# A change to a kernel

A Trainium2 kernel in raw Bass. Each change is traced through the code before it is run; then its result is given, and at the end why.

## The inputs

From the reference program:

~~~python
kernel_name = 'mk_sandwich_d2_jaxref_r8_a6b464'
~~~

The reference program's inputs, by name, type and shape:

~~~text
L0_attn_x: float32 [8, 256, 256]
L0_attn_Wq: float32 [256, 256]
L0_attn_Wk: float32 [256, 256]
L0_attn_Wv: float32 [256, 256]
L0_attn_Wo: float32 [256, 256]
L0_ffn_Wr: float32 [64, 256]
L0_ffn_router_bias: float32 [64]
L0_ffn_affinity: float32 [64, 4]
L0_ffn_te_W1: float32 [128, 256]
L0_ffn_te_b1: float32 [128]
L0_ffn_te_W2: float32 [4, 128]
L0_ffn_te_b2: float32 [4]
L0_ffn_Wg: float32 [64, 256, 64]
L0_ffn_Wu: float32 [64, 256, 64]
L0_ffn_Wd: float32 [64, 64, 256]
L0_ffn_Sg: float32 [2, 256, 256]
L0_ffn_Su: float32 [2, 256, 256]
L0_ffn_Sd: float32 [2, 256, 256]
L1_attn_Wq: float32 [128, 256]
L1_attn_Wk: float32 [128, 256]
L1_attn_Wv: float32 [256, 256]
L1_attn_Wog: float32 [256, 256]
L1_attn_Wig: float32 [8, 256]
L1_attn_big: float32 [8]
L1_attn_Wfg: float32 [8, 256]
L1_attn_bfg: float32 [8]
L1_attn_gamma: float32 [8, 32]
L1_attn_Wout: float32 [256, 256]
L1_ffn_w_gate: float32 [256, 1024]
L1_ffn_w_up: float32 [256, 1024]
L1_ffn_w_down: float32 [1024, 256]
~~~

## The kernel

This version passes the check below. Parts that the changes do not touch are left out, as marked.

~~~python
from contextlib import ExitStack
import numpy as np
import concourse.bass as bass
from concourse import mybir
ALU = mybir.AluOpType
ACT = mybir.ActivationFunctionType
AXX = mybir.AxisListType.X
F32 = mybir.dt.float32
F32R = mybir.dt.float32r
BF16 = mybir.dt.bfloat16
F16 = mybir.dt.float16
U32 = mybir.dt.uint32
P = 128
NB, T, D = 8, 256, 256
NT = NB * T // P
KC = D // P
# ... lines 17 to 20 left out
H1, QK1, DV1 = 8, 16, 32
E, FE, TOPK, ND = 64, 64, 4, 4
# ... lines 23 to 31 left out
BW = 2 * KC * P + D
NI = 8
STEPS = NUNIT * NI
CAP = 15.0
# ... lines 36 to 44 left out
def build(nc, io, out):
    ctx = ExitStack()
    with ctx:
        def sb(name, shape, dt=F32):
            return ctx.enter_context(nc.sbuf_tensor(name, shape, dt))
        def sem(name):
            return ctx.enter_context(nc.semaphore(name))
        SS = ctx.enter_context(nc.psum_tensor("S", [P, 2048], F32))
        S = [SS[:, i * 512:(i + 1) * 512] for i in range(4)]
        TT = ctx.enter_context(nc.psum_tensor("T", [P, 1024], F32))
        ZO = ctx.enter_context(nc.psum_tensor("ZO", [P, 1024], F32))
        T0, T1, Z, O = TT[:, 0:512], TT[:, 512:1024], ZO[:, 0:512], ZO[:, 512:1024]
        x_sb = sb("x_sb", [P, NT, D])
        xr = sb("xr", [P, 2, KC, NB * T], F32R)
        ident = sb("ident", [P, P])
# ... lines 60 to 69 left out
        negm = sb("negm", [P, 1])
# ... lines 71 to 74 left out
        eye1 = sb("eye1", [P, H1])
        iota = sb("iota", [P, P])
        mhalf = sb("mhalf", [P, 16])
# ... lines 78 to 84 left out
            def view(shape, dt=F32):
                n = int(np.prod(shape[1:]))
                words = n if dt in (F32, U32) else (n + 1) // 2
                v = arena[0:shape[0], at[0]:at[0] + words]
                at[0] += words
                assert at[0] * 4 <= nbytes, (name, at[0] * 4)
                if dt != F32:
                    v = v.bitcast(dt)
                if len(shape) == 3:
                    v = v.rearrange("p (a b) -> p a b", b=shape[2])
                if len(shape) == 4:
                    v = v.rearrange("p (a b c) -> p a b c", b=shape[2], c=shape[3])
                return v
# ... lines 98 to 100 left out
        view, rewind = views("attn_w", 29 * 1024)
# ... lines 102 to 121 left out
        marks, mark = (view([P, E, NT], F16) for _ in range(2))
# ... lines 123 to 127 left out
        tallies = [view([P, 512], BF16) for _ in range(2)]
# ... lines 129 to 131 left out
        wq1 = view([P, KC, 256])
        wk1 = view([P, KC, 256])
        wv1 = view([P, KC, D])
        wog1 = view([P, KC, D])
        wo1 = view([P, KC, D])
        gam = view([P, KC])
        wgates = view([P, KC, 32 + H1])
        big = view([H1, 1])
# ... lines 140 to 145 stand in the diff
        hp = parts[:, NSH * 2 * BW:NSH * 2 * BW + 4096].rearrange("p (m k t) -> p m k t", m=4, k=2)
        sel1 = parts[:, NI * 2 * BW + 2048:NI * 2 * BW + 3072].rearrange("p (h t) -> p h t", h=H1)
        gA = parts[:, NI * 2 * BW + 3072:NI * 2 * BW + 3072 + T]
# ... lines 149 to 157 left out
        q1, k1 = (qk_at[:, 4096 + i * 1024:4096 + (i + 1) * 1024].rearrange("p (k g t) -> p k g t", k=2, g=2)
# ... lines 159 to 169 left out
        view, rewind = views("work", 42 * 1024)
        xn = view([P, 2, D])
        xnT = view([P, KC, T])
        tmp = view([P, 2, D])
        vpad = [view([P, 2, H0, 2 * HD0]) for _ in range(2)]
        pt = [view([P, 2, 384]) for _ in range(6)]
# ... lines 176 to 180 left out
        sgl = [view([P, 512]) for _ in range(2)]
        hf = [view([P, 512]) for _ in range(2)]
# ... lines 183 to 189 left out
        row_hi = view([P, NT, TOPK], F16)
        row_lo = view([P, NT, TOPK], F16)
        at_lo, at_hi = ([view([P, 4, XB * TOPK], F16).rearrange("p i (x k) -> p i x k", k=TOPK) for _ in range(2)]
                        for _ in range(2))
# ... lines 194 to 198 left out
        shst = [view([P, 512]) for _ in range(2)]
# ... lines 200 to 220 left out
        v1 = view([P, 2, H1, DV1 + 1])
        eo = view([P, 2, D])
        gi = view([H1, T])
        gf = view([H1, T])
        gls = view([H1, T])
        gF = view([H1, T])
        gm = view([H1, T])
        gAf = view([H1, T])
        gG = view([H1, T])
# ... lines 230 to 243 stand in the diff
        late3 = view([P, TOPK, D])
        early3 = xn_all[:, 10:10 + TOPK, :]
        sum3 = xn_all[:, 10 + TOPK:12 + TOPK, :]
# ... lines 247 to 256 left out
        names = """x_in x_more w_qk w_a w_te w_raw0 w_raw1 w_raw2 w_raw3 w_ffn w_c pool_c const_done
# ... lines 258 to 260 left out
            t_mm t_vec t_act r_sub r_exp r_hot r_mask r_tot r_used r_ebc r_ebT r_eb r_w
            f_g f_u f_sg f_h f_hh f_hl f_wh f_wl f_blk f_rows
# ... lines 263 to 269 stand in the diff
        xnd = nc.dram_tensor("xnd", (NT * P, D), F32, kind="Internal").ap()
        yd = nc.dram_tensor("yd", (XB * P, D), F32, kind="Internal").ap()
# ... lines 272 to 278 left out
        def hold(eng, name):
            eng.sem_inc(s[name], 1)
# ... lines 281 to 289 left out
            return w.rearrange("p c (n e) -> p (c n) e", e=HD0)
        def twice(w):
# ... lines 292 to 297 stand in the diff
            return ap.to_broadcast(shape)
        @block.sync
        def _(sp):
# ... lines 301 to 312 left out
            for dst, name in ((wq1, "wq1"), (wk1, "wk1"), (wv1, "wv1"), (wog1, "wog1"), (wo1, "wo1"),
                              (wgates, "wgates"), (big, "big"), (bfg, "bfg")):
                sp.dma_start(dst, io[name]).then_inc(s["w_c"], 16)
            sp.dma_start(gam, io["gam"]).then_inc(s["w_c"], 16)
# ... lines 317 to 362 left out
        def _(pool):
            ch = Chain(pool, s["pool_c"])
            def ln_event(event, cp):
                pool.wait_ge(s["ln_mv"], event + 1)
                cp(pool.tensor_scalar(veps[:], mv[:, :, 1], LN_EPS, None, ALU.add))
                pool.tensor_tensor(rstd[:], veps[:], mhalf[:, 0:2], ALU.pow).then_inc(s["ln_rs"], 1)
# ... lines 369 to 480 left out
            def head_event(b, cp):
                pool.wait_ge(s["c_hv"], b + 1)
                cp(pool.tensor_tensor(hv, hv, den.rearrange("p t h -> p (t h)"), ALU.add))
                cp(pool.tensor_scalar(hv, hv, 1.0 / DV1, None, ALU.mult))
                pool.tensor_tensor(hv, hv, mhalf[:], ALU.pow).then_inc(s["c_hr"], 1)
# ... lines 486 to 491 left out
            pool.memset(ones1, 1.0).then_inc(s["c_ones"], 1)
# ... lines 493 to 526 left out
            for i in range(STEPS + 4):
                u, n = divmod(i, NI)
                if i >= 4:
                    k = i - 4
                    pool.wait_ge(s["d_hh"], k + 1)
                    pool.tensor_tensor(hsp[:, 1, k % 4, :], hb[:, k % 8, :], hsp[:, 0, k % 4, :],
                                       ALU.subtract).then_inc(s["d_hl"], 1)
# ... lines 534 to 542 left out
        def _(act):
            def input_copy(b):
                act.wait_ge(s["a_xt"], b + 1)
                act.activation(xn_p[:, 0], halves(O), ACT.Copy).then_inc(s["a_xtc"], 1)
            def query_copies(b, g):
                act.wait_ge(s["a_qk"], 4 * b + g + 1)
                act.activation(qh0, O[:, 0:T], ACT.Copy)
                act.activation(kh0[:, b % 2, g, :], O[:, T:2 * T], ACT.Copy).then_inc(s["a_q"], 1)
            def maxima_copy(b):
                act.wait_ge(s["a_nmt"], b + 1)
                act.activation(nmh, Z[:, 0:T], ACT.Copy).then_inc(s["a_nmh"], 1)
# ... lines 554 to 561 left out
            def output_copy(b, c):
                act.wait_ge(s["a_zn"], 2 * b + c + 1)
                act.activation(z_p[:, 0, c, :], zf, ACT.Copy).then_inc(s["a_ztc"], 1)
            def next_input_copies(b):
# ... lines 566 to 568 left out
                act.activation(xn2T, halves(O), ACT.Copy).then_inc(s["a_x2c"], 1)
                act.activation(xr[:, 0, :, b * T:(b + 1) * T], halves(O), ACT.Copy).then_inc(s["a_xall"], 1)
# ... lines 571 to 592 left out
            for w, wp, scale in ((wq0, wq_p, 0.25), (wk0, wk_p, 1.0)):
                act.activation(head_pairs(wp[:, 0]), twice(w), ACT.Copy, scale=scale).then_inc(s["a_wh"], 1)
            def high_weights(j):
                act.wait_ge(s[f"w_raw{j}"], 16)
                act.activation(wpart[:, j, 0, :], raw[:, j, :], ACT.Copy).then_inc(s["f_wh"], 1)
            for i in range(-2, NB + 2):
                attention(i)
                if i == -2:
                    act.wait_ge(s["w_a"], 48)
                    for w, wp in ((wv0, wv_p), (wo0, wo_p)):
                        act.activation(wp[:, 0], w, ACT.Copy).then_inc(s["a_wh"], 1)
# ... lines 604 to 609 left out
            act.activation(h1T[:], S[3][:, 0:NB], ACT.Gelu, bias=te_b1[:, 0:1], scale=1.0 / T).then_inc(s["t_act"], 1)
            high_weights(NSH - 1)
            def hidden_unit(n):
# ... lines 613 to 616 left out
                if n == 0:
                    act.wait_ge(s["t_vec"], 1)
                    act.activation(td[:], tl[:], ACT.Exp).then_inc(s["t_act"], 1)
                act.wait_ge(s["f_h"], n + 1)
                act.activation(hp[:, n % 4, 0, :], hf[n % 2], ACT.Copy).then_inc(s["f_hh"], 1)
            def shared_rows(q):
                act.wait_ge(s["f_blk"], q + 1)
                for k in (2 * q, 2 * q + 1):
                    if k >= 2:
                        act.wait_ge(s[f"sh_o{k % 2}"], 16 * (k // 2))
                    act.activation(shst[k % 2], (T0, T1, Z, O)[k % 4], ACT.Copy).then_inc(s["f_rows"], 1)
            def masks_by_tile():
                act.wait_ge(s["r_mask"], 1)
                act.activation(maskt, maskb.rearrange("p e i -> p i e"), ACT.Copy).then_inc(s["r_mask"], 1)
            def token_marks(c):
                act.wait_ge(s["r_hot"], 2 * c + 1)
                for i in range(4):
                    last = act.activation(at_hi[c % 2][:, i].rearrange("p x k -> p (x k)"),
                                          at_hi[c % 2][:, i].rearrange("p x k -> p (x k)"), ACT.Copy,
                                          scale=rowid[:, 4 * c + i, 0:1])
# ... lines 637 to 648 left out
            def expert_inputs(i):
# ... lines 650 to 652 left out
                act.activation(xT[:, i % 2], S[i % 2][:].rearrange("p (b c t) -> p b c t", b=2, c=KC), ACT.Copy
# ... lines 654 to 660 left out
            act.activation(comb, lg, ACT.Exp).then_inc(s["r_exp"], 1)
# ... lines 662 to 676 left out
            def input_copy1(b):
                act.wait_ge(s["c_xt"], b + 1)
                act.activation(xnT, halves(T1), ACT.Copy).then_inc(s["c_xtc"], 1)
            def gate_functions(b):
# ... lines 681 to 694 stand in the diff
                               S[2][:].rearrange("p (h e) -> p h e", e=DV1), ACT.Copy).then_inc(s["c_v"], 1)
# ... lines 696 to 703 stand in the diff
                act.wait_ge(s["c_ol"], b + 1)
                act.activation(eo, og, ACT.Exp, scale=-1.0).then_inc(s["c_eo"], 1)
# ... lines 706 to 712 stand in the diff
                act.activation(xr[:, 0, :, bass.ds(b * T, T)], halves(T0), ACT.Copy).then_inc(s["c_xhi"], 1)
            def last_high_weights(n):
                act.wait_ge(s["w_ffn"], 16 * (n // RING + 1))
                act.activation(lastw[:, n, 0, :], raw[:, n % RING, :], ACT.Copy).then_inc(s["f_wh"], 1)
            def mlstm(b, first, last):
                for h in range(H1):
# ... lines 719 to 746 stand in the diff
            projections_out(0)
            mlstm(0, True, False)
# ... lines 749 to 761 left out
            def high_hidden(i):
# ... lines 763 to 765 left out
                act.activation(hsp[:, 0, i % 4, :], hb[:, i % 8, :], ACT.Copy).then_inc(s["d_hh"], 1)
            silu(0)
            for i in range(STEPS + 3):
# ... lines 769 to 772 left out
                if i == 2:
                    head_rows_copy(NB)
# ... lines 775 to 781 left out
        def _(pe):
            def transposes(src, bank):
                for t in range(2):
                    for c in range(KC):
                        last = pe.transpose(bank[:, c * T + t * P:c * T + (t + 1) * P], src[:, t, c * P:(c + 1) * P],
# ... lines 787 to 890 left out
            def values(b, c):
# ... lines 892 to 980 left out
            def task_rows():
                pe.wait_ge(s["t_vec"], 2)
                pe.transpose(S[3][0:ND, 0:NB], td[:], ident[0:NB, 0:NB]).then_inc(s["t_mm"], 1)
# ... lines 984 to 1005 left out
            def block_table():
                pe.wait_ge(s["r_ebc"], 1)
                pe.wait_ge(s["r_used"], 3)
                pe.transpose(S[3][0:1, 0:XB], ebcol, ident[:]).then_inc(s["r_ebT"], 1)
# ... lines 1010 to 1132 left out
                if n >= AHEAD + 2:
                    down_unit(n - 2)
            down_unit(NQ * NJ - 2)
# ... lines 1136 to 1141 stand in the diff
            def gates(b):
                pe.wait_ge(s["c_xtc"], b + 1)
                for c in range(KC):
                    last = pe.matmul(T1[0:32 + H1, 0:T], wgates[:, c, :], xnT[:, c, :], start=(c == 0),
                                     stop=(c == KC - 1))
                last.then_inc(s["c_gt"], 1)
            def projections(b):
                for t in range(2):
# ... lines 1150 to 1182 stand in the diff
                            g, p0 = h // 4, 32 * (h % 4)
                            q, k = q1[p0:p0 + 2 * QK1, 1, g, :], k1[p0:p0 + 2 * QK1, i, g, :]
                            last = pe.matmul(S[h % 2][:, 256 * t:(384 if t else 256)], k[:, t * P:(t + 1) * P], q[:, t * P:T],
                                             start=(i == 0), stop=(i == 1), skip_group_check=True)
                            if t and i:
                                last.then_inc(s["c_sc"], 1)
            def values1(b, h):
                pe.wait_ge(s["c_w"], b * H1 + h + 1)
                o = h * (DV1 + 1)
                w = wt[h % 4]
                pe.matmul(Z[:, o:o + 33], w[:, 0:128], v1[:, 0, h, :], start=True, stop=True)
                pe.matmul(O[:, o:o + 33], w[:, 128:256], v1[:, 0, h, :], start=True, stop=False)
                return pe.matmul(O[:, o:o + 33], w[:, 256:384], v1[:, 1, h, :], start=False, stop=True)
            def final_input_transposes(b):
                pe.wait_ge(s["c_xn4"], b + 1)
                transposes(xn4, T0).then_inc(s["c_x4t"], 1)
            def hidden(i):
# ... lines 1200 to 1202 left out
                tok = slice(u * 512, (u + 1) * 512)
                gate_up(S[i % 2], 0, lastw[:, n], tok).then_inc(s["d_g"], 1)
                if i >= 2:
# ... lines 1206 to 1234 stand in the diff
                    hidden(0)
                    hidden(1)
            def head_rows(n):
                pe.wait_ge(s["c_ho"], n)
                pe.wait_ge(s["c_xall"], n)
                transposes(hn, T0).then_inc(s["c_hoT"], 1)
            def output_rows(n):
                pe.wait_ge(s["c_hoTc"], n)
                for t in range(2):
                    last = project(T0[:, t * D:(t + 1) * D], hT, wo1, t)
                last.then_inc(s["c_y"], 1)
# ... lines 1246 to 1252 stand in the diff
            mlstm(NB - 1, False, True)
            def down2(i):
# ... lines 1255 to 1261 stand in the diff
                    pe.wait_ge(s["d_x"], u - 1)
                rows_down((u + 1) % 2, lambda k: hsp[:, k, n % 4, :], lambda k: lastw[:, n, k, 2 * KC * P:BW],
                          n == 0, n == NI - 1).then_inc(s["d_dn"], 1)
# ... lines 1265 to 1276 left out
        def _(dve):
# ... lines 1278 to 1280 left out
            def ln_moments(srcs, ch):
                for t, src in enumerate(srcs):
                    last = dve.bn_stats(st[:, t, :], src)
# ... lines 1284 to 1287 left out
            def ln_apply(dsts, srcs):
                for t, (dst, src) in enumerate(zip(dsts, srcs)):
                    last = dve.tensor_scalar(dst, src, mv[:, t, 0:1], rstd[:, t:t + 1], ALU.subtract, ALU.mult)
# ... lines 1291 to 1309 left out
            def input_low(b):
                dve.wait_ge(s["a_xtc"], b + 1)
                dve.tensor_tensor(xn_p[:, 1], halves(O), xn_p[:, 0], ALU.subtract).then_inc(s["a_xtl"], 1)
# ... lines 1313 to 1324 left out
            def maxima(b, u):
                h = 2 * (u ^ 1)
                pair = (SS[:, 0:1024], TT[:])[u % 2].rearrange("p (r x) -> p r x", r=2)
# ... lines 1328 to 1331 left out
            def spread_maxima(b):
                dve.wait_ge(s["a_mx"], 8 * b + 8)
                dve.tensor_copy(nmx[:, :, H0:P].rearrange("p t (n h) -> p t n h", h=H0),
                                bc(nmx[:, :, 0:H0].unsqueeze(2), [P, 2, 7, H0])).then_inc(s["a_nmx"], 1)
            def maxima_low(b):
                dve.wait_ge(s["a_nmh"], b + 1)
                dve.scalar_tensor_tensor(nm0, nmh, negm[:, 0:1], Z[:, 0:T], ALU.mult, ALU.add).then_inc(s["a_nm"], 1)
            def normalise(b, c):
                dve.wait_ge(s["a_pv"], 2 * b + c + 1)
                ch(dve.reciprocal(rinv, Z[:, T:2 * T]))
                dve.tensor_tensor(zf, rinv, Z[:, 0:T], ALU.mult).then_inc(s["a_zn"], 1)
            def output_low(b, c):
                dve.wait_ge(s["a_ztc"], 2 * b + c + 1)
                dve.tensor_tensor(z_p[:, 1, c, :], zf, z_p[:, 0, c, :], ALU.subtract).then_inc(s["a_ztl"], 1)
# ... lines 1346 to 1352 left out
            def residual(b):
                both = x_sb[:, 2 * b:2 * b + 2, :]
# ... lines 1355 to 1360 left out
            def next_input_low(b):
                dve.wait_ge(s["a_x2c"], b + 1)
                dve.tensor_reduce(xmT[:, :, b:b + 1], xn2T, AXX, ALU.add).then_inc(s["a_xm"], 1)
                dve.wait_ge(s["a_xall"], b + 2)
                dve.tensor_tensor(xr[:, 1, :, b * T:(b + 1) * T], xn2T, xr[:, 0, :, b * T:(b + 1) * T],
                                  ALU.subtract).then_inc(s["a_xlo"], 1)
# ... lines 1367 to 1431 left out
            for i in range(-2, NB + 2):
                attention(i)
                if i == -2:
                    dve.wait_ge(s["w_a"], 48)
                    for k, (w, wp) in enumerate(((wv0, wv_p), (wo0, wo_p))):
                        dve.wait_ge(s["a_wh"], k + 3)
                        dve.tensor_tensor(wp[:, 1], w, wp[:, 0], ALU.subtract).then_inc(s["a_wl"], 1)
                    dve.wait_ge(s["const_done"], 1)
            assert ln_count[0] == 3 * NB
            chr_ = ch
# ... lines 1442 to 1447 left out
            def task_weights():
# ... lines 1449 to 1451 left out
                dve.tensor_scalar(td[:], td[:], tm[:, 0:1], None, ALU.mult).then_inc(s["t_vec"], 1)
            def task_copies():
                dve.wait_ge(s["t_mm"], 3)
                dve.tensor_copy(tdx, bc(S[3][0:ND, 0:NB].unsqueeze(2), [ND, NB, P])).then_inc(s["t_vec"], 1)
# ... lines 1456 to 1483 left out
            def centre_logits():
                dve.tensor_tensor(lg, lg, bc(rmx.unsqueeze(2), [P, NT, E]), ALU.subtract).then_inc(s["r_sub"], 1)
# ... lines 1486 to 1507 left out
            def ranks(k):
                dve.wait_ge(s["r_tot"], 2 + k)
                dve.tensor_tensor(rank[:, 8 * k:8 * k + 8, :], S[3][:].rearrange("p (i e) -> p i e", e=E),
                                  bc(slot0.unsqueeze(1), [P, 8, E]), ALU.add).then_inc(s["r_used"], 1)
# ... lines 1512 to 1550 left out
            def router_step(n):
# ... lines 1552 to 1559 left out
                if n == 4:
                    best_experts(range(NT // 2, NT))
                    chr_(dve.tensor_copy(topk16[:], topi[:, :, 0:TOPK].rearrange("p i k -> p k i")))
# ... lines 1563 to 1590 left out
            def weight_step(n):
# ... lines 1592 to 1594 left out
                    combine_weights()
                else:
# ... lines 1597 to 1602 stand in the diff
                    for t in range(2):
                        last = dve.scalar_tensor_tensor(sums(b)[:, t, :], gathered(b, t, k), wtop[:, 2 * b + t, k:k + 1],
                                                        sums(b)[:, t, :], ALU.mult, ALU.add)
                    ch(last)
                if TOPK - 1 in places:
                    dve.sem_inc(s["m_add"], 1)
# ... lines 1609 to 1617 left out
            def product(n):
# ... lines 1619 to 1622 left out
                dve.tensor_tensor(hf[n % 2], sgl[n % 2], S[2][:], ALU.mult).then_inc(s["f_h"], 1)
# ... lines 1624 to 1627 left out
            chr_(dve.tensor_copy(values16, bc(iota[:, 0:E].unsqueeze(2), [P, E, NT])))
            dve.tensor_copy(iotah[:], bc(iota[:].unsqueeze(2), [P, P, TOPK]))
# ... lines 1630 to 1633 left out
            for i in range(XPAIR + 1):
                if i < XPAIR:
# ... lines 1636 to 1638 left out
                    for half in range(2):
                        last = dve.tensor_tensor(hx[64 * half:64 * half + 64, i % 2, :], sgx[64:128, i % 2, :],
                                                 S[2 + i % 2][64:128, 0:256], ALU.mult)
                    last.then_inc(s["e_h"], 1)
                if i:
# ... lines 1644 to 1646 left out
                    dve.tensor_copy(ysb[:, (i - 1) % RING].rearrange("p b h d -> p h b d"),
                                    (TT, ZO)[(i - 1) % 2][:].rearrange("p (h x) -> p h x", h=2)[:, :, 0:2 * P]
# ... lines 1649 to 1654 stand in the diff
                dve.tensor_tensor(hp[:, n % 4, 1, :], hf[n % 2], hp[:, n % 4, 0, :], ALU.subtract).then_inc(s["f_hl"], 1)
            moe_sum(0, ch)
# ... lines 1657 to 1686 stand in the diff
                ln_moments([T0[:, t * D:(t + 1) * D] for t in range(2)], ch)
            def output_norm1(b, ch):
# ... lines 1689 to 1694 left out
            def final_input_norm(b):
                dve.wait_ge(s["ln_rs"], ln_at["res", b] + 1)
                ln_apply([xn4[:, t, :] for t in range(2)], [tile(2 * b + t) for t in range(2)]).then_inc(s["c_xn4"], 1)
            def final_input_low(b):
                dve.wait_ge(s["c_xhi"], b + 1)
                dve.tensor_tensor(xr[:, 1, :, bass.ds(b * T, T)], halves(T0), xr[:, 0, :, bass.ds(b * T, T)],
                                  ALU.subtract).then_inc(s["c_xall"], 1)
# ... lines 1702 to 1708 stand in the diff
                                  ALU.subtract).then_inc(s["f_wl"], 1)
            def head_product(b):
# ... lines 1711 to 1716 stand in the diff
                    weights1(b, 2 * p)
# ... lines 1718 to 1730 stand in the diff
                        input_stats1(b + 1, ch)
                pair(1)
                if first:
                    moe_add(1, ch)
                    input_stats1(1, ch)
                else:
                    if not last:
                        input_norm1(b + 1)
                    if b + 2 < NB:
                        moe_sum(b + 2, ch, range(0, 2))
                    output_stats1(b - 1, ch)
                pair(2)
                if first:
                    input_norm1(1)
                else:
                    if b + 2 < NB:
                        moe_sum(b + 2, ch, range(2, 3))
# ... lines 1748 to 1795 stand in the diff
            def product(i):
                dve.wait_ge(s["d_sg"], i + 1)
# ... lines 1798 to 1800 left out
                dve.tensor_tensor(hb[:, i % 8, :], sgl[i % 2], S[2 + i % 2][:], ALU.mult).then_inc(s["d_h"], 1)
            def compare(dst, j, i):
                dve.wait_ge(s["d_abs"], i - i % 4 + j + 1)
                return dve.tensor_tensor(dst, ab[:, 0:j, :], bc(ab[:, j:j + 1, :], [P, j, 512]), ALU.is_ge)
            c01, c02, c12, c03, c13, c23 = c1[:, 0], c2[:, 0], c2[:, 1], c3[:, 0], c3[:, 1], c3[:, 2]
            rules = (((c01, c02, ALU.add), (c03, ALU.add), ALU.is_ge, 2.0),
                     ((c12, c13, ALU.add), (c01, ALU.subtract), ALU.is_ge, 1.0),
                     ((c23, c02, ALU.subtract), (c12, ALU.subtract), ALU.is_ge, 0.0),
                     ((c03, c13, ALU.add), (c23, ALU.add), ALU.is_le, 1.0))
            def sparsify(i):
# ... lines 1811 to 1816 left out
                dve.scalar_tensor_tensor(hb[:, i % 8, :], tally, least, hb[:, i % 8, :],
                                         keep, ALU.mult).then_inc(s["d_hs"], 1)
            ROWS = (T0, T1, Z, O)
# ... lines 1820 to 1829 left out
                if k:
                    dve.sem_inc(s["d_x"], 1)
# ... lines 1832 to 1838 stand in the diff
                    output_norm1(NB - 1, ch)
                    residual1(NB - 1, ch)
                if i == 8:
                    final_input_norm(NB - 1)
                if i == 10:
                    final_input_low(NB - 1)
# ... lines 1845 to 1873 left out
def _laid_out(a):
    def kmajor(w):
        return np.ascontiguousarray(w.reshape(KC, P, -1).transpose(1, 0, 2))
    def heads(w, n, k, twice=False):
        wt = np.zeros((D, n, 32), w.dtype)
# ... lines 1879 to 1921 left out
~~~

## The check

Each version is built for the chip and then run in the instruction-level simulator with its race detector on. The run must end, and the outputs must be finite and agree with the reference within bounds. A version can fail by a data race, a semaphore race, a deadlock, NaN or inf, wrong values, a read of memory that it has not written, or a refusal by the build. The simulator fills memory that was never written with NaN and refuses most reads of bytes that still belong to an earlier tile. The race detector takes semaphore waits and drains, with what follows from them, as order. Queue order serves between TensorE's matmuls and transposes, except in the row-tile case below; on another engine it does not order a compute instruction's write after an earlier compute instruction's read, whatever the distance. It also counts as data races, when nothing orders them, two engines on one PSUM bank and 32-partition quadrant, reads included; two matmuls from different row tiles of one tiling mode into one bank and quadrant; and two Pool instructions in which different Q7 cores both read or both write the same 16 partitions, the cores being counted from each operand's start partition. A wait on an engine's compute instruction covers its earlier compute instructions. Most reads of SBUF or PSUM bytes last written under another tensor's name are refused, padding included.

## Change 1, to the kernel above

~~~diff
--- before.py
+++ after.py
@@ -140,6 +140,8 @@
         bfg = view([H1, 1])
         big15 = view([H1, 1])
         bfg15 = view([H1, 1])
+        dec2 = view([P, 384])
+        vmean = view([P, KC * H1])
         raw = sb("raw", [P, RING, BW])
         parts = sb("parts", [P, NI * 2 * BW + 4096], F32R)
         wpart = parts[:, 0:NSH * 2 * BW].rearrange("p (a k w) -> p a k w", a=NSH, k=2)
@@ -230,14 +232,13 @@
         ones1 = view([H1, T])
         gcol = view([P, 2, H1])
         em = view([P, 2, H1])
-        dec = [view([P, 384]) for _ in range(2)]
+        dec = [view([P, 384]) for _ in range(2)] + [dec2]
         wt = [view([P, 384]) for _ in range(4)]
         den = view([P, 2, H1])
         hn = view([P, 2, D])
         hc = view([P, 2, D])
         sq = hn
         hT = view([P, KC, T])
-        mu = view([P, 16])
         hv = view([P, 16])
         xn4 = view([P, 2, D])
         og = view([P, 2, D])
@@ -263,7 +264,7 @@
             x_st r_zero r_oh r_im r_inv sh_o0 sh_o1 e_xt e_xc e_gu e_sg e_h e_dn e_y e_w0 e_w1 e_w2 e_w3 e_x0 e_x1 e_x2 e_x3
             e_o0 e_o1 e_o2 e_o3 m_in m_in1 m_add
             c_xn c_xt c_xtc c_qk c_q c_k c_vog c_v c_eo c_gt c_tanh c_ef c_ls c_gates c_gT c_gcol c_em
-            c_sd c_sc c_dec c_w c_pv c_hv c_hr c_ho c_hoT c_hoTc c_y c_xn4 c_x4t c_xhi c_xall c_ones
+            c_sd c_sc c_dec c_w c_pv c_hv c_hc c_sq c_hr c_ho c_hoT c_hoTc c_y c_xn4 c_x4t c_xhi c_xall c_ones c_const
             d_g d_u d_sg d_h d_abs d_cmp d_hs d_hh d_hl d_dn d_x o_out
             turn_t c_oe c_ol c_den cha""".split()
         s = {n: sem(n) for n in names}
@@ -292,6 +293,9 @@
             return head_rows(w).unsqueeze(2).to_broadcast([P, KC * H0, 2, HD0])
         def turned_banks(b, u):
             return 0 if b == NB - 1 and u % 2 else 2
+        QK = (S[0], T1)
+        both_rows = ZO[:].rearrange("p (t x) -> p t x", t=2)[:, :, 0:H1 * (DV1 + 1)].rearrange(
+            "p t (h e) -> p t h e", e=DV1 + 1)
         def halves(bank):
             return bank[:].rearrange("p (a b) -> p a b", b=T)
         def bc(ap, shape):
@@ -681,14 +685,15 @@
                 act.wait_ge(s["c_gt"], b + 1)
                 act.activation(gi, T1[0:H1, 0:T], ACT.Tanh, bias=big15, scale=1.0 / CAP)
                 act.activation(gf, T1[32:32 + H1, 0:T], ACT.Tanh, bias=bfg15, scale=1.0 / CAP).then_inc(s["c_tanh"], 1)
+                act.preload_act_table_set("natural_log_exp_and_others")
                 act.wait_ge(s["c_tanh"], b + 1)
                 act.activation(gf, gf, ACT.Exp, scale=-CAP).then_inc(s["c_ef"], 1)
                 act.wait_ge(s["c_ef"], b + 1)
                 act.activation(gls, gf, ACT.Ln, bias=1.0).then_inc(s["c_ls"], 1)
             def query_copies1(b, g):
                 act.wait_ge(s["c_qk"], b * 2 + g + 1)
-                act.activation(q1[:, 0, g, :], S[g][:, 0:T], ACT.Copy)
-                act.activation(k1[:, 0, g, :], S[g][:, T:2 * T], ACT.Copy, scale=0.25).then_inc(s["c_q"], 1)
+                act.activation(q1[:, 0, g, :], QK[g][:, 0:T], ACT.Copy)
+                act.activation(k1[:, 0, g, :], QK[g][:, T:2 * T], ACT.Copy, scale=0.25).then_inc(s["c_q"], 1)
             def value_copies1(b):
                 act.wait_ge(s["c_vog"], b + 1)
                 act.activation(v1[:, :, :, 0:DV1].rearrange("p t h e -> p (t h) e"),
@@ -696,8 +701,11 @@
                 act.activation(og, halves(S[3]), ACT.Exp, scale=-1.0).then_inc(s["c_oe"], 1)
             def state_bounds(b):
                 act.wait_ge(s["c_gcol"], b + 1)
-                act.activation(em, T1[:, 16:32].rearrange("p (a b) -> p a b", b=H1), ACT.Exp,
-                               scale=-1.0).then_inc(s["c_em"], 1)
+                act.activation(em, Z[:, 496:512].rearrange("p (a b) -> p a b", b=H1), ACT.Exp).then_inc(s["c_em"], 1)
+            def squares(b):
+                act.wait_ge(s["c_pv"], b + 1)
+                act.activation(sq.rearrange("p t (h e) -> p t h e", e=DV1), both_rows[:, :, :, 0:DV1], ACT.Square
+                               ).then_inc(s["c_sq"], 1)
             def output_sigmoid(b):
                 act.wait_ge(s["c_oe"], b + 1)
                 act.activation(og, og, ACT.Ln, bias=1.0).then_inc(s["c_ol"], 1)
@@ -706,7 +714,6 @@
             def projections_out(b):
                 value_copies1(b)
                 query_copies1(b, 0)
-                query_copies1(b, 1)
                 state_bounds(b)
             def final_input_copy(b):
                 act.wait_ge(s["c_x4t"], b + 1)
@@ -719,28 +726,32 @@
                     if (first or last) and h % 2 == 0:
                         last_high_weights(h // 2 + (RING if last else 0))
                     act.wait_ge(s["c_sd"], b * H1 + h + 1)
-                    if h >= 2:
-                        act.wait_ge(s["c_w"], b * H1 + h - 1)
-                    act.activation(dec[h % 2][:, 0:256], S[2 + h % 2][:, 0:256], ACT.Exp, bias=gcol[:, 0, h:h + 1])
-                    act.activation(dec[h % 2][:, 256:384], S[2 + h % 2][:, 256:384], ACT.Exp,
+                    if h >= 3:
+                        act.wait_ge(s["c_w"], b * H1 + h - 2)
+                    act.activation(dec[h % 3][:, 0:256], S[2 + h % 2][:, 0:256], ACT.Exp, bias=gcol[:, 0, h:h + 1])
+                    act.activation(dec[h % 3][:, 256:384], S[2 + h % 2][:, 256:384], ACT.Exp,
                                    bias=gcol[:, 1, h:h + 1]).then_inc(s["c_dec"], 1)
-                    if h == 3 and not first:
-                        head_rows_copy(b)
+                    if h == 1:
+                        query_copies1(b, 1)
+                        if not first:
+                            head_rows_copy(b)
                     if h == (7 if first else 5) and not last:
                         input_copy1(b + 1)
+                        act.preload_act_table_set("exp_and_others")
                 if not last:
                     gate_functions(b + 1)
+                squares(b)
                 output_sigmoid(b)
                 if not first:
                     final_input_copy(b - 1)
                 if not last:
-                    act.wait_ge(s["c_eo"], b + 1)
                     projections_out(b + 1)
             def head_rows_copy(n):
                 act.wait_ge(s["c_hoT"], n)
                 act.activation(hT, halves(T0), ACT.Copy).then_inc(s["c_hoTc"], 1)
-            act.activation(em[:, 0, :], mhalf[:, 0:H1], ACT.Exp)
+            act.preload_act_table_set("exp_and_others")
             input_copy1(0)
+            act.wait_ge(s["c_const"], 1)
             gate_functions(0)
             for k in range(2):
                 act.wait_ge(s[f"sh_o{k}"], 16 * NQ)
@@ -1136,6 +1147,7 @@
             down_unit(NQ * NJ - 1)
             pe.wait_ge(s["f_rows"], 2 * NQ)
             pe.wait_ge(s["w_c"], 144)
+            pe.wait_ge(s["c_const"], 1)
             def input_transposes1(b):
                 pe.wait_ge(s["c_xn"], b + 1)
                 transposes(xn, T1).then_inc(s["c_xt"], 1)
@@ -1150,33 +1162,45 @@
                     project(S[2][:, t * D:(t + 1) * D], xnT, wv1, t)
                     last = project(S[3][:, t * D:(t + 1) * D], xnT, wog1, t)
                 last.then_inc(s["c_vog"], 1)
-                for g in range(2):
-                    for w, o in ((wq1, 0), (wk1, T)):
-                        for c in range(KC):
-                            last = pe.matmul(S[g][:, o:o + T], w[:, c, g * P:(g + 1) * P], xnT[:, c, :],
-                                             start=(c == 0), stop=(c == KC - 1))
-                    last.then_inc(s["c_qk"], 1)
+                queries_keys(b, 0)
+                gate_columns(b)
+                decays(b, 0)
+                queries_keys(b, 1)
+            def queries_keys(b, g):
+                if g:
+                    pe.wait_ge(s["c_tanh"], b + 1)
+                for w, o in ((wq1, 0), (wk1, T)):
+                    for c in range(KC):
+                        last = pe.matmul(QK[g][:, o:o + T], w[:, c, g * P:(g + 1) * P], xnT[:, c, :],
+                                         start=(c == 0), stop=(c == KC - 1))
+                last.then_inc(s["c_qk"], 1)
             def gate_columns(b):
                 pe.wait_ge(s["c_gates"], b + 1)
-                hold(pe, "turn_t")
+                pe.wait_ge(s["c_em"], b)
                 for i, src in enumerate((gG, gm)):
                     for t in range(2):
-                        o = (2 * i + t) * H1
-                        last = pe.transpose(T1[:, o:o + H1], src[:, t * P:(t + 1) * P], ident[0:H1, 0:H1])
+                        o = 480 + (2 * i + t) * H1
+                        last = pe.transpose(Z[:, o:o + H1], src[:, t * P:(t + 1) * P], ident[0:H1, 0:H1])
                 last.then_inc(s["c_gT"], 1)
-            def scores1(b, pair):
-                heads = (2 * pair, 2 * pair + 1)
+            def decays(b, pair):
                 if pair:
-                    pe.wait_ge(s["c_w"], b * H1 + 2 * pair)
-                for h in heads:
+                    pe.wait_ge(s["c_dec"], b * H1 + 2 * pair)
+                else:
+                    pe.wait_ge(s["c_v"], b + 1)
+                    pe.wait_ge(s["c_oe"], b + 1)
+                for h in (2 * pair, 2 * pair + 1):
                     dc = S[2 + h % 2]
                     pe.matmul(dc[:, 0:128], identb[:], mask_st[:], start=True, stop=False, skip_group_check=True)
                     pe.matmul(dc[:, 256:384], identb[:], mask_st[:], start=False, stop=False, skip_group_check=True)
                     pe.matmul(dc[:, 0:256], sel1[:, h, :], gA[:, 0:256], start=False, stop=True, skip_group_check=True)
                     pe.matmul(dc[:, 256:384], sel1[:, h, :], gA[:, 128:256], start=False, stop=True,
                               skip_group_check=True).then_inc(s["c_sd"], 1)
-                if not pair:
-                    pe.wait_ge(s["c_k"], b * 2 + 2)
+            def scores1(b, pair):
+                heads = (2 * pair, 2 * pair + 1)
+                if pair:
+                    pe.wait_ge(s["c_w"], b * H1 + 2 * pair)
+                if pair % 2 == 0:
+                    pe.wait_ge(s["c_k"], b * 2 + pair // 2 + 1)
                 for t in range(2):
                     for i in range(2):
                         for h in heads:
@@ -1206,29 +1230,29 @@
                     pe.wait_ge(s["d_h"], i - 1)
                 gate_up(S[2 + i % 2], 1, lastw[:, n], tok).then_inc(s["d_u"], 1)
             def mlstm(b, first, last):
-                pe.wait_ge(s["c_v"], b + 1)
-                pe.wait_ge(s["c_oe"], b + 1)
                 for p in range(H1 // 2 + 1):
                     if p < H1 // 2:
+                        if p:
+                            decays(b, p)
                         scores1(b, p)
-                    if p == 1 and not first:
+                    if p == 0 and not first:
                         head_rows(b)
+                    if p == 3 and not (first or last):
+                        gates(b + 1)
                     if p:
                         values1(b, 2 * p - 2)
                         last_mm = values1(b, 2 * p - 1)
                     if p == 1 and not first:
                         output_rows(b)
                     if p == (3 if first else 2) and not last:
-                        pe.wait_ge(s["c_em"], b + 1)
                         input_transposes1(b + 1)
-                    if p == (4 if first else 3) and not last:
+                    if p == 4 and first:
                         gates(b + 1)
                 last_mm.then_inc(s["c_pv"], 1)
                 if not first:
                     final_input_transposes(b - 1)
                 if not last:
                     projections(b + 1)
-                    gate_columns(b + 1)
                 else:
                     pe.wait_ge(s["f_wl"], NSH + NI)
                     pe.wait_ge(s["c_xall"], 3)
@@ -1246,7 +1270,6 @@
             input_transposes1(0)
             gates(0)
             projections(0)
-            gate_columns(0)
             mlstm(0, True, False)
             with pe.Fori(1, NB - 1) as b:
                 mlstm(b, False, False)
@@ -1255,7 +1278,7 @@
                 u, n = divmod(i, NI)
                 pe.wait_ge(s["d_hl"], i + 1)
                 if i == 0:
-                    pe.wait_ge(s["c_hv"], NB)
+                    pe.wait_ge(s["c_hc"], NB)
                 if i == NI:
                     pe.wait_ge(s["c_xall"], NB + 1)
                 if n == 0 and u >= 2:
@@ -1597,6 +1620,22 @@
                     slot_weights((n - 4) // 3, (n - 4) % 3)
                 if n == 15:
                     dve.sem_inc(s["r_w"], 1)
+            def second_constants(n):
+                values = wv1.rearrange("p c (h e) -> p (c h) e", e=DV1)
+                if n == 0:
+                    dve.wait_ge(s["w_c"], 144)
+                    chr_(dve.tensor_reduce(vmean, values, AXX, ALU.add))
+                    chr_(dve.tensor_scalar(vmean, vmean, 1.0 / DV1, None, ALU.mult))
+                if n == 1:
+                    dve.tensor_tensor(values, values, bc(vmean.unsqueeze(2), [P, KC * H1, DV1]), ALU.subtract)
+                if n == 2:
+                    for c in range(KC):
+                        dve.tensor_scalar(wo1[:, c, :], wo1[:, c, :], gam[:, c:c + 1], None, ALU.mult)
+                    dve.tensor_scalar(big15, big, 1.0 / CAP, None, ALU.mult)
+                    dve.tensor_scalar(bfg15, bfg, 1.0 / CAP, None, ALU.mult)
+                if n == 3:
+                    dve.tensor_copy(sel1, bc(eye1[:].unsqueeze(2), [P, H1, P]))
+                    dve.tensor_copy(gA, bc(ident[:, 127:128], [P, T])).then_inc(s["c_const"], 1)
             def moe_sum(b, ch, places=range(TOPK)):
                 dve.wait_ge(s["m_in1" if b % 2 else "m_in"], 16 * 9 * (b // 2 + 1))
                 for k in places:
@@ -1649,6 +1688,8 @@
                                     .rearrange("p h (b d) -> p h b d", b=2)).then_inc(s["e_y"], 1)
                 if 8 <= i < 24:
                     weight_step(i - 8)
+                if 24 <= i < 28:
+                    second_constants(i - 24)
             for n in range(AHEAD, NQ * NJ):
                 product(n)
                 dve.wait_ge(s["f_hh"], n + 1)
@@ -1657,30 +1698,27 @@
             moe_stats(0, ch)
             moe_add(0, ch, tmp0)
             input_stats1(0, ch)
-            dve.wait_ge(s["w_c"], 144)
-            dve.tensor_scalar(big15, big, 1.0 / CAP, None, ALU.mult)
-            dve.tensor_scalar(bfg15, bfg, 1.0 / CAP, None, ALU.mult)
             def input_norm1(b):
                 dve.wait_ge(s["ln_rs"], ln_at["in", b] + 1)
                 ln_apply([xn[:, t, :] for t in range(2)], [tile(2 * b + t) for t in range(2)]).then_inc(s["c_xn"], 1)
             def scans(b, ch):
                 dve.wait_ge(s["c_ls"], b + 1)
-                dve.tensor_scalar(gi, gi, CAP, None, ALU.mult)
-                ch(dve.tensor_scalar(gls, gls, -1.0, None, ALU.mult))
-                dve.tensor_tensor_scan(gF, ones1, gls, 0.0, ALU.mult, ALU.add)
-                ch(dve.tensor_tensor_scan(gm, gls, gi, 0.0, ALU.add, ALU.max))
+                ch(dve.tensor_scalar(gi, gi, -CAP, None, ALU.mult))
+                dve.tensor_tensor_scan(gF, ones1, gls, 0.0, ALU.mult, ALU.subtract)
+                ch(dve.tensor_tensor_scan(gm, gls, gi, 0.0, ALU.add, ALU.min))
             def gate_rows(b, ch):
-                ch(dve.tensor_tensor(gAf, gF, gm, ALU.subtract))
+                ch(dve.tensor_tensor(gAf, gF, gm, ALU.add))
                 ch(dve.tensor_copy(gA[0:H1, :], gAf))
                 dve.tensor_tensor(gA[32:32 + H1, :], gAf, gA[0:H1, :], ALU.subtract)
-                dve.tensor_tensor(gG, gi, gF, ALU.subtract).then_inc(s["c_gates"], 1)
+                dve.tensor_tensor(gG, gi, gF, ALU.add).then_inc(s["c_gates"], 1)
             def gate_columns(b):
                 dve.wait_ge(s["c_gT"], b + 1)
-                dve.tensor_copy(gcol, T1[:, 0:16].rearrange("p (a b) -> p a b", b=H1)).then_inc(s["c_gcol"], 1)
+                dve.tensor_scalar(gcol, Z[:, 480:496].rearrange("p (a b) -> p a b", b=H1), -1.0, None, ALU.mult
+                                  ).then_inc(s["c_gcol"], 1)
             def key_value_copies(b, g):
                 dve.wait_ge(s["c_q"], b * 2 + g + 1)
-                dve.scalar_tensor_tensor(q1[:, 1, g, :], q1[:, 0, g, :], negm[:, 0:1], S[g][:, 0:T], ALU.mult, ALU.add)
-                dve.scalar_tensor_tensor(k1[:, 1, g, :], S[g][:, T:2 * T], 0.25, k1[:, 0, g, :], ALU.mult, ALU.subtract
+                dve.scalar_tensor_tensor(q1[:, 1, g, :], q1[:, 0, g, :], negm[:, 0:1], QK[g][:, 0:T], ALU.mult, ALU.add)
+                dve.scalar_tensor_tensor(k1[:, 1, g, :], QK[g][:, T:2 * T], 0.25, k1[:, 0, g, :], ALU.mult, ALU.subtract
                                          ).then_inc(s["c_k"], 1)
             def output_stats1(b, ch):
                 dve.wait_ge(s["c_y"], b + 1)
@@ -1702,7 +1740,7 @@
             def weights1(b, h):
                 dve.wait_ge(s["c_dec"], b * H1 + h + 1)
                 dve.wait_ge(s["c_sc"], b * H1 + h + 1)
-                dve.tensor_tensor(wt[h % 4], dec[h % 2], S[h % 2][:, 0:384], ALU.mult).then_inc(s["c_w"], 1)
+                dve.tensor_tensor(wt[h % 4], dec[h % 3], S[h % 2][:, 0:384], ALU.mult).then_inc(s["c_w"], 1)
             def last_low_weights(n):
                 dve.wait_ge(s["f_wh"], NSH + n + 1)
                 dve.tensor_tensor(lastw[:, n, 1, :], raw[:, n % RING, :], lastw[:, n, 0, :],
@@ -1711,6 +1749,7 @@
                 hnf = hn.rearrange("p t (h e) -> p (t h) e", e=DV1)
                 hcf = hc.rearrange("p t (h e) -> p (t h) e", e=DV1)
                 dve.wait_ge(s["c_hr"], b + 1)
+                dve.wait_ge(s["c_hc"], b + 1)
                 dve.tensor_tensor(hnf, hcf, bc(hv.unsqueeze(2), [P, 16, DV1]), ALU.mult).then_inc(s["c_ho"], 1)
             def mlstm(b, ch, first, last):
                 def pair(p):
@@ -1718,13 +1757,13 @@
                     weights1(b, 2 * p + 1)
                     if first or last:
                         last_low_weights(p + (RING if last else 0))
+                if not first:
+                    head_product(b - 1)
                 pair(0)
+                key_value_copies(b, 1)
                 if first:
                     moe_stats(1, ch)
                 else:
-                    head_product(b - 1)
-                    if b >= 2:
-                        final_input_low(b - 2)
                     if b + 1 < NB:
                         moe_add(b + 1, ch)
                     if not last:
@@ -1748,48 +1787,40 @@
                     output_norm1(b - 1, ch)
                     residual1(b - 1, ch)
                 pair(3)
-                if not first and b + 2 < NB:
-                    moe_sum(b + 2, ch, range(3, TOPK))
                 if not first:
+                    if b + 2 < NB:
+                        moe_sum(b + 2, ch, range(3, TOPK))
                     final_input_norm(b - 1)
                 if b + 2 < NB:
                     if first:
                         moe_sum(b + 2, ch)
                     moe_stats(b + 2, ch)
                 dve.wait_ge(s["c_pv"], b + 1)
-                both = ZO[:].rearrange("p (t x) -> p t x", t=2)[:, :, 0:H1 * (DV1 + 1)].rearrange(
-                    "p t (h e) -> p t h e", e=DV1 + 1)
+                both = both_rows
                 ch(dve.tensor_copy(den, both[:, :, :, DV1]))
                 ch(dve.scalar_tensor_tensor(den, den, -1.0, den, ALU.mult, ALU.max))
                 dve.tensor_tensor(den, den, em, ALU.max).then_inc(s["c_den"], 1)
-                means = mu.rearrange("p (t h) -> p t h", t=2)
-                ch(dve.tensor_reduce(means, both[:, :, :, 0:DV1], AXX, ALU.add))
-                ch(dve.tensor_scalar(mu, mu, 1.0 / DV1, None, ALU.mult))
                 sqf = sq.rearrange("p t (h e) -> p (t h) e", e=DV1)
-                ch(dve.tensor_tensor(hc.rearrange("p t (h e) -> p t h e", e=DV1), both[:, :, :, 0:DV1],
-                                     bc(means.unsqueeze(3), [P, 2, H1, DV1]), ALU.subtract))
-                ch(dve.tensor_tensor(sq, hc, hc, ALU.mult))
+                dve.wait_ge(s["c_sq"], b + 1)
                 dve.tensor_reduce(hv, sqf, AXX, ALU.add).then_inc(s["c_hv"], 1)
                 if not last:
                     scans(b + 1, ch)
                     gate_rows(b + 1, ch)
+                dve.wait_ge(s["c_eo"], b + 1)
+                dve.tensor_tensor(hc.rearrange("p t (h e) -> p t h e", e=DV1), both[:, :, :, 0:DV1],
+                                  eo.rearrange("p t (h e) -> p t h e", e=DV1), ALU.mult).then_inc(s["c_hc"], 1)
+                if not last:
+                    gate_columns(b + 1)
                     key_value_copies(b + 1, 0)
-                    gate_columns(b + 1)
-                    key_value_copies(b + 1, 1)
-                dve.wait_ge(s["c_eo"], b + 1)
-                ch(dve.tensor_tensor(hc, hc, eo, ALU.mult))
+                if not first:
+                    final_input_low(b - 1)
             input_norm1(0)
             dve.wait_ge(s["c_ones"], 1)
-            for c in range(KC):
-                dve.tensor_scalar(wo1[:, c, :], wo1[:, c, :], gam[:, c:c + 1], None, ALU.mult)
-            dve.tensor_copy(sel1, bc(eye1[:].unsqueeze(2), [P, H1, P]))
-            ch(dve.tensor_copy(gA, bc(ident[:, 127:128], [P, T])))
             moe_sum(1, ch)
             scans(0, ch)
             gate_rows(0, ch)
             gate_columns(0)
-            for g in range(2):
-                key_value_copies(0, g)
+            key_value_copies(0, 0)
             for b in range(NB):
                 mlstm(b, ch, b == 0, b == NB - 1)
             base += 4 * NB
@@ -1832,7 +1863,6 @@
             def last_rows(i):
                 if i == 0:
                     head_product(NB - 1)
-                    final_input_low(NB - 2)
                 if i == 5:
                     output_stats1(NB - 1, ch)
                 if i == 6:
~~~

### Trace

1. Hunks in order:
   - `dec2` and `vmean` join the weights arena. `mu` leaves the work arena and `dec` becomes three buffers.
   - New semaphores `c_hc`, `c_sq`, `c_const`.
   - `QK = (S[0], T1)`: the second query/key group moves from S[1] to T1. `both_rows` names the Z and O rows.
   - ACT: table preloads, query copies from `QK`, `state_bounds` reading Z[:, 496:512], new `squares`, `dec[h % 3]`, group 1 copies after head 1, the `c_eo` wait dropped.
   - PE: `queries_keys`, `gate_columns` into Z[:, 480:512], `decays` split off, loop order changed, calls to `gate_columns` folded into `projections`.
   - DVE: `second_constants`, signs of the scans flipped, `gcol` negated from Z, `head_product` before `pair(0)`, mean removal dropped, `hc` taken straight from `both_rows` times `eo` with `c_hc`, `final_input_low` moved.

2. Constants. Is `vmean` written before use? At n = 0 the reduce and the scale pass through `chr_`. At n = 1 the subtraction reads `vmean`. `wv1` is then ready, and PE and ACT wait `c_const` >= 1 before their second-stage use. The increment sits on the copy into `gA`, the last DVE instruction of `second_constants`, and a wait covers earlier ones. Centring `wv1` per head makes the value means zero, so dropping the mean later is algebraically sound: the denominator column 33 is separate. This closes.

3. Signs. `gi` becomes -CAP·tanh, and `gls` is now the positive softplus. gF = gF·1 - gls, the same gF. gm = min(gls + gm, -i) is the negated old running maximum. gAf = gF + gm equals the old gF - gm, and gG = gi + gF is the old one negated, which `gcol` multiplies by -1. `em` is exp of the negated maximum, as before with scale -1. The values agree.

4. `dec[h % 3]`. Head 3 reuses slot 0 and waits `c_w` >= 8b + 1, head 0's product. Head 7 waits 8b + 5, that is head 4, slot 1. Across batches `squares(b)` waits `c_pv`, which follows every `values1` and so every `c_w`. Slots close.

5. S[2] and S[3]. `decays(b, 0)` waits `c_v` and `c_oe` at b + 1, the ACT readers of the projections. Pair 3 waits `c_dec` >= 8b + 6, heads 0 to 5 evacuated. No bank overlap here.

6. T1. `queries_keys(b, 1)` waits `c_tanh` >= b + 1, so the tanh reads of T1 are over. The next writer is `input_transposes1(b + 1)` at p = 2 (p = 3 when first). `scores1(b, 2)` precedes it and waits `c_k` >= 2b + 2, the DVE copy of group 1, which itself waited for ACT through `c_q`. Does this wait form a cycle? ACT makes the group 1 copies after head 1, DVE takes them after `pair(0)`, and pair 0 needs only `c_k` >= 2b + 1. It drains.

7. The moved `gates(b + 1)` at p = 3 waits `c_xtc`. ACT reaches `input_copy1` at h = 5, which needs `c_sd` for head 5 (issued at p = 2) and `c_xt` (also p = 2). DVE `input_norm1` follows `pair(1)`. No deadlock shows.

8. Z before the value matmuls. For batch 0, PE transposes into columns 480 to 511. DVE then reads 480:496 after `c_gT`, and ACT reads 496:512 after `c_gcol`. `values1` waits `c_w`, which needs `c_dec`, issued on ACT after `state_bounds`, and DVE's own `gate_columns`. So writing Z in `values1` is ordered after both reads.

9. Z after the value matmuls, taking b = 0 going to b + 1 = 1. Which accesses to Z remain when PE writes its columns for batch 1? PE: after `last_mm.then_inc(s["c_pv"], 1)` comes `projections(1)`, whose `queries_keys(1, 0)` is followed by `gate_columns(1)`:
   `pe.wait_ge(s["c_gates"], b + 1)`, here >= 2, and `pe.wait_ge(s["c_em"], b)`, here >= 1.
   Both `c_v` waits come only afterwards in `decays`.

10. DVE in `mlstm(0)`: waits `c_pv` >= 1, copies `den` from `both`, waits `c_sq` >= 1 for ACT's squares, reduces `hv`, runs `scans(1)` and `gate_rows(1)`. The last instruction there is `dve.tensor_tensor(gG, ...).then_inc(s["c_gates"], 1)`, bringing `c_gates` to 2. Only after that come `dve.wait_ge(s["c_eo"], b + 1)` and the product `hc = both[:, :, :, 0:DV1] * eo`, with `both = both_rows`, that is ZO columns 0 to 263 of each bank.

11. So the den read and the ACT squares are ordered before PE's transposes: both precede `c_gates` = 2. The `hc` read is not, since it is issued after the increment that frees PE. Does the other wait help? `c_em` >= 1 was met by `state_bounds(0)`, which ACT issues before batch 0's `dec` activations, so it says nothing about `hc`.

12. Could another PE wait supply the order? `c_hc` is waited on only in `down2` at i = 0, with NB. In `mlstm(b)` for b >= 1, `final_input_transposes(b - 1)` waits `c_xn4`, whose DVE instruction precedes `c_pv`. `projections` prints no wait before `queries_keys(b, 0)`. `gates(b + 1)` waits `c_xtc`, earlier as well. In the reverse direction, DVE waits `c_gT` only in `gate_columns(b + 1)`, after `hc`, so `hc` is not held until the transposes end either.

13. Footprint: transposes of [8, 128] rows land on all 128 partitions of Z, columns 480 to 511. The `hc` product reads Z columns 0 to 263 on all 128 partitions. The columns differ but the bank is the same 2 KiB, on all four quadrants. The Trainium skill's PSUM page says a TensorE write and a VectorE read of one bank and quadrant collide even at disjoint columns. The old code put these transposes in T1, which `hc` never touched.

14. Other places. `sq` is `hn`: ACT writes it after `c_pv`, and the earlier transposes of `hn` were waited for by `head_rows_copy` through `c_hoT`. `em`'s rewrite waits `c_gcol`, after the `den` maximum. The arena totals are left out: the growth in the weights arena is 400 words, 1600 bytes, against an unprinted total.

15. Forecast: the unordered pair of step 13 exists for every b below NB - 1, whatever the timing, since neither semaphore path joins it. The race detector should report a bank conflict on Z between PE's `gate_columns` and DVE's `hc` product. The arena total and the table preload are the unseen build risks, ranked below.

Verdict before the run: it fails with a data race (chance of passing: 6 in 100).

### Result

The version failed with a data race.

~~~text
PsumBankConflict: PSUM bank conflict (core 0): Activation READ(ZO) and the earlier DVE READ(ZO) both use PSUM bank 6, partitions 0-31, and nothing orders them: the earlier instruction is DVE instruction #883 and engine Activation is only synchronized with DVE instructions through #869.
Prior Instruction I-12465 : DVE TensorCopy wait:S[c_pv]>=1 out=[dt.float32@work_set+6960:[[10752, 128], [1, 16]]] in=[dt.float32@ZO_set+32:[[1024, 128], [512, 2], [33, 8]]]  update:S[cha]++1
Current Instruction I-4459 : ACT Activation wait:S[c_pv]>=1 out=[dt.float32@work_set+6976:[[10752, 128], [1, 512]]] in=[dt.float32@ZO_set:[[1024, 128], [512, 2], [33, 8], [1, 32]], 0, 1, 0] func=ActivationFunctionType.Square  update:S[c_sq]++1
~~~

## Trying a fix

The message sets DVE's copy of `den` from ZO (#883) against ACT's Square in `squares(0)`. Both wait only `c_pv` >= 1, so both may read bank 6, which is Z, at once; ACT is synchronized with DVE only through #869. The change moved the squares to ACT. DVE's `c_sq` wait follows the copy and orders only later reads. `squares` needs a wait on `c_den`, whose increment follows the copy. Two more orders are missing. As steps 9 to 13 found, PE's `gate_columns(b + 1)` can write Z during the `hc` read, so it must wait `c_hc`. The dropped ACT wait on `c_eo` also ordered the Exp's read of `og` before the next batch's write of `og`; `c_vog` does not supply that.

~~~diff
--- before.py
+++ after.py
@@ -705,4 +705,5 @@
             def squares(b):
                 act.wait_ge(s["c_pv"], b + 1)
+                act.wait_ge(s["c_den"], b + 1)
                 act.activation(sq.rearrange("p t (h e) -> p t h e", e=DV1), both_rows[:, :, :, 0:DV1], ACT.Square
                                ).then_inc(s["c_sq"], 1)
@@ -746,4 +747,5 @@
                     final_input_copy(b - 1)
                 if not last:
+                    act.wait_ge(s["c_eo"], b + 1)
                     projections_out(b + 1)
             def head_rows_copy(n):
@@ -1178,4 +1180,5 @@
                 pe.wait_ge(s["c_gates"], b + 1)
                 pe.wait_ge(s["c_em"], b)
+                pe.wait_ge(s["c_hc"], b)
                 for i, src in enumerate((gG, gm)):
                     for t in range(2):
~~~

The ZO reads now run in the order `den`, squares, `hc`, and PE's transposes into Z follow. No cycle appears: `c_den` needs only `c_pv` and the earlier `em`, while `hc` needs `c_eo` and `c_ls`, which ACT signals before the next projections. Each counter rises once per batch, so the thresholds b + 1 and b fit. The main risk is another missing order in the reshuffled loop or in the left-out lines. Chance of passing: 77 in 100.

The patched version failed with a data race.

~~~text
RaceCondition: Single-core race (core 0)
WRITE(work) without proper synchronization with prior op READ(work) which is DVE instruction #1284, but this WRITE is only synchronized with DVE instructions through #1282.
Prior Instruction I-13235 : DVE TensorTensor wait:S[c_eo]>=8 out=[dt.float32@work_set+7488:[[10752, 128], [1, 512]]] in=[dt.float32@ZO_set:[[1024, 128], [512, 2], [33, 8], [1, 32]], dt.float32@work_set+2064:[[10752, 128], [1, 512]]] op=AluOpType.mult  update:S[c_hc]++1
Current Instruction I-13240 : DVE TensorTensor wait:S[d_u]>=1 out=[dt.float32@work_set+2560:[[10752, 128], [1, 512]]] in=[dt.float32@work_set:[[10752, 128], [1, 512]], dt.float32@S_set+1024:[[2048, 128], [1, 512]]] op=AluOpType.mult  update:S[d_h]++1
~~~

### A second try, on top of the first

The first try closed the ZO fault: the run now passes every batch, and another fault that the first one hid shows. The prior op is batch 7's `hc` product, DVE #1284, reading `eo` at work words 2064 to 2575. The current op is `product(0)`, writing `hb[:, 0, :]` at words 2560 to 3071, so 16 words overlap. DVE's queue does not order a write after an earlier read, and DVE had waited only through #1282. Before the change `ch(dve.tensor_tensor(hc, hc, eo, ALU.mult))` likely supplied the wait, as `Chain` does. The change replaced it by an increment of `c_hc`, which DVE next awaits in `head_product(NB - 1)`. DVE must wait `c_hc` >= NB before it reuses the arena. The end of the last `mlstm` precedes every later DVE write; `product` would guard only `hb`.

~~~diff
--- before.py
+++ after.py
@@ -1818,4 +1818,6 @@
                 if not first:
                     final_input_low(b - 1)
+                if last:
+                    dve.wait_ge(s["c_hc"], NB)
             input_norm1(0)
             dve.wait_ge(s["c_ones"], 1)
~~~

`c_hc` rises once per batch and reaches 8 with the instruction that the wait must cover, so the count fits and DVE waits only on its own earlier work. The wait also covers the `hv` reduction, #1283. Inside the batches `head_product` already waits `c_hc`. What remains is a fault in the final stage or its left-out lines, such as another buffer laid over the same arena, or values outside the bounds. Chance of passing: 80 in 100.

The patched version passed the check.

The run confirms the whole patched version (not run on a chip). Together the waits cure the reported faults; those on `c_eo` and PE's `c_hc` were not tested alone. The squares wait for all of `den`, though its copy would do, and PE's transposes into Z can no longer overlap the `hc` product. "`product` would guard only `hb`" is false: a wait in `product(0)` also covers later DVE instructions. That `ch` likely supplied the old wait rests on left-out `Chain`.

## Why change 1 failed

The deciding rule, that two engines' reads collide in one bank and quadrant, is in the check's text and the Trainium skill's PSUM page. A shared wait on the producer releases both readers and orders neither. Before the change DVE did the squaring itself (`sq, hc, hc`), and no printed ACT instruction read the value rows.

That page measured ScalarE and VectorE reads raising `PSUM_COLLISION` even on disjoint columns, with mostly wrong data. A chip would be harmed if the reads overlap, which the shared release permits but does not force (not run).

The second fault falls under another rule of the check: on DVE, queue order does not order a write after an earlier read, whatever the distance.

The trace in hindsight. The outcome was right, but the forecast named another pair than the reported one. Step 11 set "the den read and the ACT squares" side by side against PE's transposes and never against each other; that pair is the reported one. Step 15's forecast pair, "PE's `gate_columns` and DVE's `hc` product", was reported by neither failing run. It does look unordered in the printed code; the patched version orders it with PE's wait on `c_hc`, which no run tested alone.

Step 1 lists `hc` "with `c_hc`" and "the `c_eo` wait dropped", but no step asks which later writes the removed waits had held back. The second reported fault lay there.

Step 13's "Z columns 0 to 263" is 0 to 262 for `hc`: 7·33 + 31. Step 9's "Both `c_v` waits" are one on `c_v` and one on `c_oe`. Step 12's "only in `down2`" holds for PE alone: DVE's `head_product` waits on `c_hc` too, and PE's `head_rows` follows it through `c_ho`, but only after `gate_columns`, so the conclusion stands. Step 14's arena total rested on left-out lines; the build completed, which settles that doubt.

To carry over. When part of a PSUM read moves from VectorE to ScalarE, check the two engines' reads of that bank against each other: a shared wait on the producing matmul releases both and orders neither. When a wait after an instruction is dropped, check also the later writes, on the same engine too, over what that instruction reads.
